# Transformer block: cross-attention, residual, normalisation and integer-quantized gated feed-forward

A Trainium2 kernel in raw Bass, and a series of changes to it. Each change is traced through the code, then its result is given.

`Chain` collects instructions into one queue per engine; `add` returns a token (semaphore, count), and a later instruction that lists the token waits for that count unless its engine has already waited for it. Attention over 32 row tiles forms most of its products from high and low parts of each operand, and the residual rows `x1` are stored to `out` while the normalised rows go to `n2d`. The feed-forward part runs 8 batches of 11 chunks: PE writes the gate product to a QO bank and the up product to an SP bank, chosen by `n % 2` (the first half of the last chunk goes to PTP), ACT applies Silu into one of three `sil` slots, and DVE forms `h` and its largest absolute value in `hmx`. `whole_scale` then reduces `hmx` to one scale, `quant_h` writes integers into `hq`, and `down_part` and `down_out` form the rows that are added to `out`.

## The inputs

The reference program's inputs, by name, type and shape:

~~~text
x: float32 [8, 512, 512]
ctx_768: float32 [8, 77, 384]
L0_xattn_Wq: float32 [512, 512]
L0_xattn_Wk: float32 [384, 512]
L0_xattn_Wv: float32 [384, 512]
L0_xattn_Wo: float32 [512, 512]
L0_xattn_bo: float32 [512]
L0_ffn_clip_x: float32 [1]
L0_ffn_clip_down: float32 [1]
L0_ffn_w_gate: float32 [1408, 512]
L0_ffn_w_up: float32 [1408, 512]
L0_ffn_w_down: float32 [512, 1408]
~~~

## The kernel

This version passes the check below. Parts that the changes do not touch are left out, as marked.

~~~python
import concourse.bass as bass
from concourse import mybir
from contextlib import ExitStack
class Chain:
    def __init__(self, nc, ctx):
        self.nc, self.ctx = nc, ctx
        self.sems, self.count = {}, {}
        self.queue = {k: [] for k in ("pe", "act", "dve", "pool", "sp")}
        self.seen = {k: {} for k in self.queue}
    def add(self, engine, fn, waits=(), sig=None, by=1):
        need = []
        for tok in waits:
            if tok is None:
                continue
            name, value = tok
            if self.seen[engine].get(name, 0) < value:
                self.seen[engine][name] = value
                need.append((self.sems[name], value))
        sem = None
        if sig is not None:
            if sig not in self.sems:
                self.sems[sig] = self.ctx.enter_context(self.nc.semaphore(sig))
                self.count[sig] = 0
            sem = self.sems[sig]
            self.count[sig] += by
        self.queue[engine].append((need, fn, sem, by))
        return (sig, self.count[sig]) if sig is not None else None
    def dma(self, engine, out, in_, waits, sig):
        f32, f32r = mybir.dt.float32, mybir.dt.float32r
        out, in_ = (v.bitcast(f32) if v.dtype == f32r else v for v in (out, in_))
        return self.add(engine, lambda e: e.dma_start(out, in_), waits, sig, 16)
    def dma_turn(self, out, in_, waits, sig):
        return self.add("sp", lambda e: e.dma_start_transpose(out, in_), waits, sig, 16)
    def dma_add(self, out, in_, waits, sig):
        return self.add("pool", lambda e: e.dma_start(out, in_, accum_op=mybir.AluOpType.add), waits, sig, 16)
    def run(self, engine, e):
        for need, fn, sem, by in self.queue[engine]:
            for s, v in need:
# ... lines 39 to 42 left out
class Tokens(dict):
    def get(self, key):
        return None if isinstance(key, int) and key < 0 else self[key]
def block_kernel(nc, x, xT, ctxT, Wq, Wk, Wv, Wo, bo, clip_x, clip_h, w_gate, w_up, w_down, out):
    f32, f32r, bf16 = mybir.dt.float32, mybir.dt.float32r, mybir.dt.bfloat16
    ALU, ACT, AX = mybir.AluOpType, mybir.ActivationFunctionType, mybir.AxisListType
    NB, L, H, D, I = 8, 77, 8, 512, 1408
    NT, NI = 32, 11
    HL = H * L
    MAGIC = 12582912.0
    EPS = 1e-5
    DEPTH = 6
    ctx = ExitStack()
    with ctx:
        c = Chain(nc, ctx)
        add, dma = c.add, c.dma
        def sb(stack, name, shape, dt=f32):
            return stack.enter_context(nc.sbuf_tensor(name, shape, dt))
        def dram(name, shape, dt):
            return nc.dram_tensor(name, shape, dt, kind="Internal").ap()
        vd = dram("v_halves", (NB * L, 2, D), f32)
        out_v = out.rearrange("(t p) d -> t p d", p=128)
        n2d = dram("n2_rows", (NT, 128, D), f32)
        wgud = dram("wgu_ints", (2 * I, D), bf16)
        wdd = dram("wd_ints", (D, I), bf16)
        hd = dram("h_spill", (2, 128, NI * 512), f32)
        identF = sb(ctx, "identF", [128, 128])
        identB = sb(ctx, "identB", [128, 128], bf16)
        ones = sb(ctx, "ones", [128, 128])
        bob = sb(ctx, "bob", [128, D])
        sdb = sb(ctx, "sdb", [128, D])
        r8 = sb(ctx, "r8", [128, NT])
        va = sb(ctx, "va", [128, NT])
        vb = sb(ctx, "vb", [128, NT])
        r2 = sb(ctx, "r2", [128, NT])
        mr2 = sb(ctx, "mr2", [128, NT])
        mhalf = sb(ctx, "mhalf", [128, 1])
        magic = sb(ctx, "magic", [128, 1])
        amx = sb(ctx, "amx", [128, NT])
        hmx = sb(ctx, "hmx", [128, NB * NI + 1])
        mv1 = sb(ctx, "mv1", [128, NT, 2])
        mv2 = sb(ctx, "mv2", [128, NT, 2])
        bn1 = sb(ctx, "bn1", [128, 2, 6])
        bn2 = sb(ctx, "bn2", [128, 2, 6])
        wmx = sb(ctx, "wmx", [128, 26])
        wsc = sb(ctx, "wsc", [128, 26])
        wiv = sb(ctx, "wiv", [128, 26])
        fsc = sb(ctx, "fsc", [128, 22])
        mx8 = sb(ctx, "mx8", [128, 2, H])
        sm8 = sb(ctx, "sm8", [128, 2, H])
        rs8 = sb(ctx, "rs8", [128, 2, H])
        clips = sb(ctx, "clips", [128, 2])
        sge = sb(ctx, "sge", [128, 2])
        sgp = sb(ctx, "sgp", [128, 2])
# ... lines 97 to 105 left out
        XR = 9
# ... lines 107 to 122 left out
        UR = 3
        RR = 4
        P = sb(late, "P", [128, UR, HL])
        PN = sb(late, "PN", [128, 2, 640])
# ... lines 127 to 143 left out
        SR = 3
# ... lines 145 to 148 left out
        QO = ctx.enter_context(nc.psum_tensor("QO", [128, 1024], f32))
        SP = ctx.enter_context(nc.psum_tensor("SP", [128, 1024], f32))
        PTP = ctx.enter_context(nc.psum_tensor("PTP", [128, 1024], f32))
        WOP = ctx.enter_context(nc.psum_tensor("WOP", [128, 512], f32))
        MI = ctx.enter_context(nc.psum_tensor("MI", [128, 512], f32))
        state = {"use": 0, "banks": [QO[:, 0:512], QO[:, 512:1024]], "free": [(), ()]}
        def three(ps, pairs):
            def fn(e):
                n = len(pairs)
                for i, (lh, ll, rh, rl) in enumerate(pairs):
                    e.matmul(ps, lh, rh, start=(i == 0), stop=False)
                    e.matmul(ps, lh, rl, start=False, stop=False)
                    m = e.matmul(ps, ll, rh, start=False, stop=(i == n - 1))
                return m
            return fn
        def qo_bank(pairs_of, width, rows, waits):
            at = state["use"] % len(state["banks"])
            state["use"] += 1
            bank = state["banks"][at][0:rows, 0:width]
            return at, bank, add("pe", three(bank, pairs_of), [*state["free"][at], *waits], "qo_mm")
        def qo_product(pairs_of, width, rows, waits, outs, out_waits):
            at, bank, t = qo_bank(pairs_of, width, rows, waits)
            for k, (view, hi, lo) in enumerate(outs(bank)):
                th = add("act", lambda e, a=hi, b=view: e.activation(a, b, ACT.Copy), [t, *out_waits],
                         "qo_hi")
                tl = add("dve", lambda e, a=lo, b=view, h_=hi: e.tensor_tensor(
# ... lines 175 to 177 left out
            return last
        def copy(engine, dst, src, waits, sig):
            if engine == "act":
                return add("act", lambda e: e.activation(dst, src, ACT.Copy), waits, sig)
            return add(engine, lambda e: e.tensor_copy(dst, src), waits, sig)
        def less(engine, dst, a, b, waits, sig):
            return add(engine, lambda e: e.tensor_tensor(dst, a, b.bitcast(f32), ALU.subtract), waits, sig)
        ctx_v = ctxT.rearrange("(k p) n -> k p n", p=128)
        wk_v = Wk.rearrange("(k p) n -> k p n", p=128)
        wq_v = Wq.rearrange("(k p) n -> p k n", p=128)
        t_lk = {}
        def load_k(k):
            dma("sp", ctr[:, k, :], ctx_v[k], [], f"ld_k{k}")
            t_lk[k] = dma("act", wkr[:, k, :], wk_v[k], [], f"ld_k{k}")
        load_k(0)
        dma("sp", wqr[:, 0:2, :], wq_v[:, 0:2, :], [], "ld_wq")
        t_wq = dma("act", wqr[:, 2:4, :], wq_v[:, 2:4, :], [], "ld_wq")
        load_k(1)
        load_k(2)
        xT_v = xT.rearrange("(k p) n -> p k n", p=128)
        def load_xT(b, waits):
            return dma("sp", xTr[:, :, :], xT_v[:, :, b * 512:(b + 1) * 512], waits, "ld_xT")
        t_xT = {0: load_xT(0, [])}
        t_wv = dma("sp", wvr[:, :, :], Wv.rearrange("(k p) n -> p k n", p=128), [], "ld_wv")
        x_v = x.rearrange("(t p) d -> t p d", p=128)
        t_xn = Tokens()
        def load_xn(n, waits):
            t_xn[n] = dma("sp", xn[:, n % XR, :], x_v[n], waits, f"ld_xn{n % XR}")
        load_xn(0, [])
        t_wo = dma("sp", wor[:, :, :], Wo.rearrange("(k p) n -> p k n", p=128), [], "ld_wo")
        for n in range(1, 4):
            load_xn(n, [])
        t_bo = dma("sp", bob[:, :], bo.partition_broadcast(128), [], "ld_bo")
        dma("sp", clips[:, 0:1], clip_x.partition_broadcast(128), [], "ld_clip")
        t_clip = dma("sp", clips[:, 1:2], clip_h.partition_broadcast(128), [], "ld_clip")
        t_ones = add("pool", lambda e: e.memset(ones[:, :], 1.0), [], "c_one")
        t_kz = add("pool", lambda e: e.memset(kst[:, :, :, :], 0.0), [], "c_kz")
        t_mh = add("pool", lambda e: e.memset(mhalf[:, :], -0.5), [], "c_mh")
        t_mg = add("pool", lambda e: e.memset(magic[:, :], MAGIC), [], "c_mg")
        t_id = []
        for m in (identF, identB):
            t = add("pool", lambda e, m=m: e.memset(m[:, :], 0.0), [], "c_id")
            t_id.append(add("pool", lambda e, m=m: e.affine_select(
                out=m[:, :], in_=m[:, :], compare_op=ALU.not_equal, fill=1.0, base=0,
# ... lines 222 to 224 left out
        def split_k(k):
            t_ch[k] = copy("act", cts[:, 0, k, :], ctr[:, k, :], [t_lk[k]], "sp_hi")
            t_kh[k] = copy("act", wks[:, 0, k, :], wkr[:, k, :], [t_lk[k]], "sp_hi")
            t_cl[k] = less("dve", cts[:, 1, k, :], ctr[:, k, :], cts[:, 0, k, :], [t_ch[k]], "sp_lo")
            t_kw[k] = less("dve", wks[:, 1, k, :], wkr[:, k, :], wks[:, 0, k, :], [t_kh[k]], "sp_lo")
        k_banks = [QO[:, 0:512], QO[:, 512:1024], SP[:, 0:512], SP[:, 512:1024], PTP[:, 0:512],
                   PTP[:, 512:1024], MI[:, :], WOP[:, :]]
        def k_mm(m, k, which, waits):
            half, j = m // 4, m % 4
            s = slice(half * 308, half * 308 + 308)
            w = slice(j * 128, j * 128 + 128)
            def fn(e):
                for i in which:
                    r = e.matmul(k_banks[m][:, 0:308], wks[:, int(i == 1), k, w], cts[:, int(i == 2), k, s],
                                 start=(k == 0 and i == 0), stop=(k == 2 and i == 1))
                return r
            return add("pe", fn, waits, "qo_mm")
        def warm_up(e):
            for _ in range(12):
                m = e.matmul(WOP[:, 0:128], ones[:, :], ones[:, :], start=True, stop=True)
            return m
# ... lines 246 to 263 left out
        def centre(k):
            t_wqc[k] = add("dve", lambda e: e.scalar_tensor_tensor(
                out=wqr[:, k, :], in0=WOP[:, :], scalar=-1.0 / D, in1=wqr[:, k, :],
                op0=ALU.mult, op1=ALU.add), [t_cs], "wq_c")
        def split_wq(k, engine):
            t_wqh[k] = copy("act", wqs[:, 0, k, :], wqr[:, k, :], [t_wqc[k]], "sp_hi")
            if engine is not None:
                t_wql[k] = less(engine, wqs[:, 1, k, :], wqr[:, k, :], wqs[:, 0, k, :], [t_wqh[k]],
                                "wq_lo_" + engine)
        def first_xT(k):
            t_xh0[k] = copy("act", xTs[:, 0, k, :], xTr[:, k, :], [t_xT[0]], "xT_hi")
        def first_lo(k):
            t_xl[k] = less("dve", xTs[:, 1, k, :], xTr[:, k, :], xTs[:, 0, k, :], [t_xh0[k]], "xT_lo_dve")
# ... lines 277 to 327 left out
        def split_hi(b, k):
            t_xhs[b, k] = copy("act", xTs[:, 0, k, :], xTr[:, k, :], [t_xT[b], t_qh[b - 1, 3]], "xT_hi")
        def split_lo(b, k, engine="pool"):
            t = less(engine, xTs[:, 1, k, :], xTr[:, k, :], xTs[:, 0, k, :], [t_xhs[b, k]],
                     "xT_lo_" + engine)
            t_xTs[b] = [u for u in (t_xTs[b] if b in t_xTs else []) if u[0] != t[0]] + [t]
# ... lines 334 to 341 left out
                    def fn(e, k=k):
                        e.matmul(bank, pairs[k][0], pairs[k][2], start=(k == 0), stop=False)
                        e.matmul(bank, pairs[k][0], pairs[k][3], start=False, stop=False)
                        return e.matmul(bank, pairs[k][1], pairs[k][2], start=False, stop=(k == 3))
# ... lines 346 to 353 left out
        def load_vb(b):
            waits = [t_v[(b * L + L - 1) // 128], t_v[b * L // 128], t_PV.get(b - 1), t_vb["zero"]]
            for half in range(2):
                c0 = half * 64
# ... lines 358 to 366 left out
        def S_bank(n):
            return QO if n == 30 else SP
# ... lines 369 to 377 left out
            def fn(e):
                for j in range(4):
                    o = S_bank(n)[:, (j // 2) * 512 + (j % 2) * 154:(j // 2) * 512 + (j % 2) * 154 + 154]
                    m = e.matmul(o, qs[:, b % 2, j, w], kst[:, b, j, :], start=(j % 2 == 0), stop=True,
                                 skip_group_check=True)
                return m
            t_S[n] = add("pe", fn, [t_q[b], *t_kl, *free], "S_mm")
        def S4(n):
            return S_bank(n)[:, :].rearrange("p (a c) -> p a c", a=2)[:, :, 0:308].rearrange(
                "p a (h l) -> p a h l", h=4)
        t_mx, t_ag1, t_sum, t_rec = [Tokens() for _ in range(4)]
        def soft_max(n):
            mx = mx8[:, n % 2, :].rearrange("p (a h) -> p a h", a=2)
            t_mx[n] = add("dve", lambda e: e.reduce_max(mx, S4(n), AX.X), [t_S[n], t_sub.get(n - 2)],
                          "sm_max")
        def soft_sub(n):
            u = P[:, n % UR, 0:HL].rearrange("p (a h l) -> p a h l", a=2, h=4)
            mb = mx8[:, n % 2, :].rearrange("p (a h) -> p a h", a=2).unsqueeze(3).broadcast_to(
                [128, 2, 4, L])
            t_sub[n] = add("dve", lambda e: e.tensor_tensor(u, S4(n), mb, ALU.subtract),
                           [t_mx[n], t_norm.get(n - UR), t_wkl, t_ctxl], "sm_sub")
        def soft_exp(n):
            t_exp[n] = add("act", lambda e: e.activation(P[:, n % UR, 0:HL], P[:, n % UR, 0:HL], ACT.Exp,
                                                         scale=r8[:, n:n + 1]),
                           [t_sub[n], t_r8[n]], "sm_exp")
        def soft_sum(n):
            u = P[:, n % UR, 0:HL].rearrange("p (h l) -> p h l", h=H)
            t_sum[n] = add("dve", lambda e: e.reduce_sum(sm8[:, n % 2, :], u, AX.X), [t_exp[n]], "sm_sum")
        def soft_rec(n):
            t_rec[n] = add("dve", lambda e: e.reciprocal(rs8[:, n % 2, :], sm8[:, n % 2, :]),
                           [t_sum[n], t_norm.get(n - 2)], "sm_rec")
# ... lines 409 to 415 left out
        def PT_bank(n):
            return QO if n == 30 else PTP
        def PT(n):
            free = t_sub[30] if n == 30 else t_pl[29] if n == 31 else t_pl.get(n - 1)
            def fn(e):
                for k in range(5):
                    m = e.transpose(PT_bank(n)[:, k * 128:k * 128 + 128], PN[:, n % 2, k * 128:k * 128 + 128],
                                    identF[:, :])
                return m
            t_PT[n] = add("pe", fn, [t_norm[n], free, t_pz, t_idF, *t_kl], "PT")
        def PT_src(n):
            return PT_bank(n)[:, 0:640].rearrange("p (k c) -> p k c", k=5)
        def PT_high(n):
            b, t = n // 4, n % 4
            w = slice(t * 128, t * 128 + 128)
            t_ph[n] = copy("act", pts[:, 0, :, w], PT_src(n), [t_PT[n], t_PV.get(b - 1), t_wol, t_wvl], "PT_hi")
        def PT_low(n):
            w = slice(n % 4 * 128, n % 4 * 128 + 128)
            t_pl[n] = less("dve", pts[:, 1, :, w], PT_src(n), pts[:, 0, :, w], [t_ph[n]], "PT_lo")
# ... lines 435 to 444 left out
            def fn(e):
                for i, (hv, hp) in enumerate(((0, 0), (0, 1), (1, 0))):
                    for j in range(4):
                        q = slice(32 * j, 32 * j + 32)
                        m = e.matmul(banks[j][1], vbd[q, hv, 4, :], pts[q, hp, 4, :], start=(i == 0), stop=False)
                return m
            add("pe", fn, [t_pl[4 * b + 3], t_vb[b], *(t for bank in banks for t in bank[2])], "qo_mm")
        def PV(b, j):
            at, bank, _ = pv_at[b][j]
            def fn(e):
                e.matmul(bank, vbd[:, 0, j, :], pts[:, 0, j, :], start=False, stop=False)
                e.matmul(bank, vbd[:, 0, j, :], pts[:, 1, j, :], start=False, stop=False)
                return e.matmul(bank, vbd[:, 1, j, :], pts[:, 0, j, :], start=False, stop=True)
            t_PV[b] = add("pe", fn, [], "qo_mm")
            hi, lo = os_[:, 0, j, :], os_[:, 1, j, :]
            waits = [t_Wo.get(4 * b - 1)] + t_flat
            th = add("act", lambda e: e.activation(hi, bank, ACT.Copy), [t_PV[b], *waits], "qo_hi")
            t_oss[b, j] = add("dve", lambda e: e.tensor_tensor(lo, bank, hi.bitcast(f32), ALU.subtract),
                              [th, *waits], "qo_lo")
            if j < 2:
                state["free"][at] = (t_oss[b, j],)
        def wo_bank(n):
            return {30: PTP[:, 0:512], 31: SP[:, 0:512]}.get(n, (WOP, MI)[n % 2][:, :])
        def wo(n):
# ... lines 469 to 471 left out
            for j in range(4):
                def fn(e, j=j):
                    e.matmul(wo_bank(n), os_[:, 0, j, w], wos[:, 0, j, :], start=(j == 0), stop=False)
                    e.matmul(wo_bank(n), os_[:, 0, j, w], wos[:, 1, j, :], start=False, stop=False)
                    return e.matmul(wo_bank(n), os_[:, 1, j, w], wos[:, 0, j, :], start=False,
                                    stop=(j == 3))
                t_Wo[n] = add("pe", fn, [t_oss[b, j] if b == 7 else t_oss[b, 1], t_wol, free, t_c], "Wo_mm")
        def first_stats(n):
            t_bn1[n] = add("dve", lambda e: e.bn_stats(out=bn1[:, n % 2, :], in_=xn[:, n % XR, :]),
                           [t_xn[n]], "st1")
        def first_aggr(n):
            t_ag1[n] = add("dve", lambda e: e.bn_aggr(out=mv1[:, n, :], in_=bn1[:, n % 2, :]),
                           [t_bn1[n]], "ag1")
        def first_scale(n):
            t1 = add("pool", lambda e: e.tensor_scalar(va[:, n:n + 1], mv1[:, n, 1:2], EPS, 64.0,
                                                       ALU.add, ALU.mult), [t_ag1[n]], "va")
            t_r8[n] = add("pool", lambda e: e.tensor_tensor(r8[:, n:n + 1], va[:, n:n + 1], mhalf[:, :],
                                                            ALU.pow), [t1, t_mh], "r8")
        def first_bias(n):
            t_xb[n] = add("pool", lambda e: e.tensor_tensor(xn[:, n % XR, :], xn[:, n % XR, :],
                                                            bob[:, :], ALU.add), [t_bn1[n], t_bo], "xb")
        def residual(n, engine="dve"):
            k = n % RR
            t_x1[n] = add(engine, lambda e: e.tensor_tensor(x1[:, k, :], wo_bank(n), xn[:, n % XR, :],
                                                           ALU.add),
                          [t_Wo[n], t_xb[n], t_x1s.get(n - RR), t_n2.get(n - RR)] + t_flat, "x1" if engine == "dve" else "x1_p")
            t_x1s[n] = dma("sp", out_v[n], x1[:, k, :], [t_x1[n]], f"st_x1_{k}")
        def second_stats(n):
            t_st2[n] = add("dve", lambda e: e.bn_stats(out=bn2[:, n % 2, :], in_=x1[:, n % RR, :]),
                           [t_x1[n]], "st2")
        def second_aggr(n):
            t_mv2[n] = add("dve", lambda e: e.bn_aggr(out=mv2[:, n, :], in_=bn2[:, n % 2, :]), [t_st2[n]],
                           "ag2")
        def second_scale(n):
            t1 = add("pool", lambda e: e.tensor_scalar(vb[:, n:n + 1], mv2[:, n, 1:2], EPS, 1.0,
                                                       ALU.add, ALU.mult), [t_mv2[n]], "vb")
            t2 = add("pool", lambda e: e.tensor_tensor(r2[:, n:n + 1], vb[:, n:n + 1], mhalf[:, :],
                                                       ALU.pow), [t1, t_mh], "r2")
            t_r2[n] = add("pool", lambda e: e.tensor_scalar(mr2[:, n:n + 1], mv2[:, n, 0:1],
                                                            r2[:, n:n + 1], -1.0, ALU.mult, ALU.mult),
                          [t2], "mr2")
        def normed(n):
            k = n % RR
            t_n2[n] = add("act", lambda e: e.activation(n2[:, k, :], x1[:, k, :], ACT.Identity,
                                                        bias=mr2[:, n:n + 1], scale=r2[:, n:n + 1]),
                          [t_r2[n], t_n2s.get(n - RR), t_am.get(n - RR)], "n2")
            t_n2s[n] = dma("sp", n2d[n], n2[:, k, :], [t_n2[n]], f"st_n2_{k}")
        def largest(n):
            t_am[n] = add("dve", lambda e: e.tensor_reduce(amx[:, n:n + 1], n2[:, n % RR, :], AX.X,
                                                           ALU.max, apply_absolute_value=True),
                          [t_n2[n]], "amx")
        def last_normed(n):
            k = n % RR
            t_n2[n] = add("dve", lambda e: e.tensor_scalar(n2[:, k, :], x1[:, k, :], mv2[:, n, 0:1], r2[:, n:n + 1],
                                                           ALU.subtract, ALU.mult),
                          [t_r2[n], t_n2s[n - RR], t_am[n - RR]], "n2_d")
            t_n2s[n] = dma("sp", n2d[n], n2[:, k, :], [t_n2[n]], f"st_n2_{k}")
# ... lines 529 to 532 left out
        W_ORDER = [*range(22)]
        for at, tile in ((4, 22), (8, 23), (12, 24), (16, 25)):
            W_ORDER.insert(at, tile)
        def w_row(i):
            i = W_ORDER[i]
            return (wg_v[i], 4) if i < 11 else (wu_v[i - 11], 4) if i < 22 else (wd_v[i - 22], NI)
        def w_load(i):
            src, n = w_row(i)
            t_wr[i] = dma("sp", wraw[:, i % 2, 0:n * 128], src, [t_wb.get(i - 2), t_wol, t_wvl],
                          f"ld_w{i % 2}")
        def w_top(i):
            v = wraw[:, i % 2, 0:w_row(i)[1] * 128]
            t_wmx[i] = add("dve", lambda e: e.tensor_reduce(wmx[:, i:i + 1], v, AX.X, ALU.max,
                                                            apply_absolute_value=True), [t_wr[i]], "w_mx")
        def w_scale(i):
            at = W_ORDER[i]
            t_wsc[i] = add("dve", lambda e: e.tensor_scalar_mul(wsc[:, at:at + 1], wmx[:, i:i + 1],
                                                                1.0 / 127.0), [t_wmx[i]], "w_sc")
        def w_inverse(i):
            t_wiv[i] = add("dve", lambda e: e.reciprocal(
                wiv[:, i:i + 1], wsc[:, W_ORDER[i]:W_ORDER[i] + 1]), [t_wsc[i]],
                           "w_iv")
        def w_round(i):
            n = w_row(i)[1]
            v = wraw[:, i % 2, 0:n * 128]
            t_wy[i] = add("act", lambda e: e.activation(v, v, ACT.Identity, bias=magic[:, :],
                                                        scale=wiv[:, i:i + 1]), [t_wiv[i], t_mg], "w_y")
# ... lines 560 to 608 left out
        DEFER = (1, 2)
# ... lines 610 to 613 left out
            def when(key, fn, *args):
                if on[key]:
                    fn(*args)
            def x_in():
                if s + 4 >= XR and s + 4 < NT:
                    load_xn(s + 4, [t_x1.get(s + 4 - XR)])
            def turned():
                PT(s)
                PT_high(s)
# ... lines 623 to 775 left out
        def load_n2(b, waits):
            for tt in range(4):
                t_nl[b, tt] = dma("sp", n2b[:, b % 2, tt, :], n2d[4 * b + tt], waits, f"ld_n2b{b % 2}{tt}")
        def load_wgu(k):
            c.dma_turn(wgu[:, :].rearrange("p (k n) -> p k n", k=4)[:, k, :], wgud[:, k * 128:k * 128 + 128],
                     [t_qh[7, 3], t_ws[24], t_ws[25]], "ld_wgu")
        def last_batch():
            def second(n):
                second_stats(n)
                second_aggr(n)
                second_scale(n)
# ... lines 787 to 889 left out
        def spread_scale(e):
            for r in range(4):
                m = e.matmul(QO[:, 512 + r * 128:640 + r * 128], ones[:, :], wraw[:, 0, r * 128:r * 128 + 128],
                             start=True, stop=True)
            return m
        t = add("pe", spread_scale, [t_dg, t_oss[7, 1]], "sd_mm")
        t_sdb = copy("act", sdb[:, :], QO[:, 512:1024], [t], "sdb")
        def keep_clock(n):
            def fn(e):
                for _ in range(n):
                    m = e.matmul(WOP[:, 0:128], ones[:, :], ones[:, :], start=True, stop=True)
                return m
            add("pe", fn, [t_x1[30]])
        def whole_scale(which, src, diag, diag_waits, waits, ahead, behind):
            keep_clock(ahead)
            a = add("dve", lambda e: e.tensor_reduce(gcol[:, which:which + 1], src, AX.X, ALU.max), waits,
                    "g_col")
            a = add("dve", lambda e: e.tensor_scalar_mul(diag, identF[:, :], gcol[:, which:which + 1]),
                    [a, *diag_waits], "g_dg")
            a = add("pe", lambda e: e.matmul(MI[:, 0:128], ones[:, :], diag, start=True, stop=True),
                    [a], "g_mm")
            keep_clock(behind)
            a = add("dve", lambda e: e.reduce_max(gtop[:, which:which + 1], MI[:, 0:128], AX.X), [a],
                    "g_top")
            a = add("dve", lambda e: e.tensor_scalar(g2[:, which, 0:1], gtop[:, which:which + 1],
                                                     sg[:, which:which + 1], 1.0 / 127.0, ALU.mult,
                                                     ALU.mult), [a, t_sg], "g_out")
            return add("dve", lambda e: e.reciprocal(g2[:, which, 1:2], g2[:, which, 0:1]), [a], "g_out")
        t_g1 = whole_scale(0, amx[:, :], wraw[:, 1, 0:128], [t_wb[25], t_ws[25]],
                           [("amx", c.count["amx"])], 20, 14)
        flown = [t_x1s[n] for n in range(28, 32)] + [t_n2s[n] for n in range(28, 32)]
        t_wdl = c.dma_turn(wd[:, :, :], wdd, flown + [t_g1, t_sdb, t_ws[24], t_ws[25]], "ld_wd")
        PB = PTP[:, :].bitcast(bf16)
        t_q1, t_q2, t_qt, t_nT, t_g, t_u, t_sil, t_h, t_hm = [Tokens() for _ in range(9)]
        t_qd = Tokens()
        t_xy = Tokens()
        def quant_y(b, tt):
            v = n2b[:, b % 2, tt, :]
            if b == 0 and tt == 0:
                t_xy[4 * b + tt] = add("dve", lambda e: e.tensor_scalar(
                    v, v, g2[:, 0, 1:2], MAGIC, ALU.mult, ALU.add), [t_nl[b, tt], t_g1], "x_y0")
            else:
                t_xy[4 * b + tt] = add("act", lambda e: e.activation(
                    v, v, ACT.Identity, bias=magic[:, :], scale=g2[:, 0, 1:2]), [t_nl[b, tt], t_g1], "x_y")
        def quant_top(b, tt):
            n = 4 * b + tt
            t_q1[n] = add("dve", lambda e: e.tensor_scalar(qb[:, tt, :], n2b[:, b % 2, tt, :], -MAGIC,
                                                           127.0, ALU.add, ALU.min),
                          [t_xy[n], t_qt.get(n - 4), t_g1], "x_q")
        def quant_low(b, tt):
            n = 4 * b + tt
            t_qd[n] = add("dve", lambda e: e.tensor_scalar_max(qb[:, tt, :], qb[:, tt, :], -128.0),
                          [t_q1[n]], "x_q2")
        def turn(b, tt, engine="act"):
            n = 4 * b + tt
            def fn(e):
                for k in range(4):
                    m = e.transpose(PB[:, (n % 2) * 1024 + k * 128:(n % 2) * 1024 + k * 128 + 128],
                                    qb[:, tt, k * 128:k * 128 + 128], identB[:, :])
                return m
            t_qt[n] = add("pe", fn, [t_qd[n], t_nT.get(n - 2)], "x_tr")
            t_nT[n] = copy(engine, nT[:, b % 2, tt, :, :],
                           PB[:, (n % 2) * 1024:(n % 2) * 1024 + 512].rearrange("p (k c) -> p k c", k=4),
                           [t_qt[n], t_u.get((b - 2) * NI + NI - 1), t_g1],
                           "x_T_" + engine)
        def turn_group(b):
            t = c.dma_turn(nT[:, b % 2].rearrange("p t k c -> p (t k) c"), qb[:, :, :].rearrange("p t d -> p (t d)"),
                           [t_qd[4 * b + 3], t_u.get((b - 2) * NI + NI - 1)], "x_turn")
            for tt in range(4):
                t_qt[4 * b + tt] = t_nT[4 * b + tt] = t
        def ffn(b, ic):
            n = b * NI + ic
            wv_ = wgu[:, :].rearrange("p (k n) -> p k n", k=4)
            gp = QO[:, (n % 2) * 512:(n % 2) * 512 + 512]
            up = SP[:, (n % 2) * 512:(n % 2) * 512 + 512]
            def prod(ps, col):
                def fn(e):
                    for k in range(4):
                        m = e.matmul(ps, wv_[:, k, col:col + 128], nT[:, b % 2, :, k, :], start=(k == 0),
                                     stop=(k == 3))
                    return m
                return fn
            if n > 1:
                t_g[n] = add("pe", prod(gp, ic * 128), [t_nT[4 * b + 2], t_nT[4 * b + 3], t_sil[n - 2]], "g_mm1")
                t_u[n] = add("pe", prod(up, I + ic * 128), [t_h[n - 2]], "u_mm")
            t_sil[n] = add("act", lambda e: e.activation(sil[:, n % SR, :], gp, ACT.Silu,
                                                         scale=fsc[:, ic:ic + 1]),
                           [t_g[n], t_fs, t_h.get(n - SR)], "silu")
            hv = h[:, b % DEPTH, ic, :]
            t_h[n] = add("dve", lambda e: e.scalar_tensor_tensor(
                out=hv, in0=up, scalar=fsc[:, 11 + ic:12 + ic], in1=sil[:, n % SR, :], op0=ALU.mult,
                op1=ALU.mult), [t_u[n], t_sil[n], t_sp.get(b - DEPTH)] + (flown if b == 4 else []), "h")
            t_hm[n] = add("dve", lambda e: e.tensor_reduce(hmx[:, n:n + 1], hv, AX.X, ALU.max,
                                                           apply_absolute_value=True), [t_h[n]], "hmx")
        def last_chunk():
            n, b, ic = NB * NI - 1, NB - 1, NI - 1
            wv_ = wgu[:, :].rearrange("p (k n) -> p k n", k=4)
            for half in range(2):
                w = slice(half * 256, half * 256 + 256)
                at = (n % 2) * 512
                gp = QO[:, at:at + 256] if half else PTP[:, 0:256]
                up = SP[:, at:at + 256] if half else PTP[:, 512:768]
                for ps, col, into in ((gp, ic * 128, t_g), (up, I + ic * 128, t_u)):
                    def fn(e, ps=ps, col=col, half=half):
                        for k in range(4):
                            m = e.matmul(ps, wv_[:, k, col:col + 128], nT[:, b % 2, 2 * half:2 * half + 2, k, :],
                                         start=(k == 0), stop=(k == 3))
                        return m
                    into[n] = add("pe", fn, [t_nT[4 * b + 3], t_nT[3]] + ([t_sil[n - 2], t_h[n - 2]] if half else []),
                                  "g_mm1" if into is t_g else "u_mm")
                sv = sil[:, n % SR, w]
                t_sil[n] = add("act", lambda e, sv=sv, gp=gp: e.activation(sv, gp, ACT.Silu, scale=fsc[:, ic:ic + 1]),
                               [t_g[n], t_h[n - SR]], "silu")
                hv = h[:, b % DEPTH, ic, w]
                t_h[n] = add("dve", lambda e, hv=hv, up=up, sv=sv: e.scalar_tensor_tensor(
                    out=hv, in0=up, scalar=fsc[:, 11 + ic:12 + ic], in1=sv, op0=ALU.mult, op1=ALU.mult),
                             [t_u[n], t_sil[n], t_sp[b - DEPTH]], "h")
                t_hm[n] = add("dve", lambda e, hv=hv, at=n + half: e.tensor_reduce(
                    hmx[:, at:at + 1], hv, AX.X, ALU.max, apply_absolute_value=True), [t_h[n]], "hmx")
        def first_rows(tt):
            wv_ = wgu[:, :].rearrange("p (k n) -> p k n", k=4)
            w = slice(tt * 128, tt * 128 + 128)
            for ic in range(2):
                for bank, col, into in ((QO, ic * 128, t_g), (SP, I + ic * 128, t_u)):
                    def fn(e, bank=bank, col=col, ic=ic):
                        for k in range(4):
                            m = e.matmul(bank[:, ic * 512:ic * 512 + 512][:, w], wv_[:, k, col:col + 128],
                                         nT[:, 0, tt, k, :], start=(k == 0), stop=(k == 3))
                        return m
                    into[ic] = add("pe", fn, [t_nT[tt], t_wgu, t_sdb], "g_mm1" if into is t_g else "u_mm")
        t_sp = Tokens()
        for tt in (0, 1, 2):
            quant_y(0, tt)
        for tt in (0, 1, 2):
            quant_top(0, tt)
            quant_low(0, tt)
        turn(0, 0, "act")
        turn(0, 1, "dve")
        first_rows(0)
        quant_y(0, 3)
        turn(0, 2, "act")
        first_rows(1)
        quant_top(0, 3)
        quant_low(0, 3)
        turn(0, 3, "dve")
        t_fs = add("dve", lambda e: e.tensor_scalar_mul(fsc[:, :], wsc[:, 0:22], g2[:, 0, 0:1]),
                   [t_g1], "fsc")
        first_rows(2)
        first_rows(3)
        for b in range(NB):
            for ic in range(NI):
                if (b, ic) == (NB - 1, NI - 1):
                    last_chunk()
                    continue
                ffn(b, ic)
                if b + 1 < NB and ic in (0, 2, 4, 6):
                    quant_y(b + 1, ic // 2)
                    quant_top(b + 1, ic // 2)
                    quant_low(b + 1, ic // 2)
                if b + 1 < NB and ic == 6:
                    turn_group(b + 1)
            if b + 2 < NB:
                load_n2(b + 2, [t_q1[4 * b + 3]] + [t_n2s[4 * (b + 2) + tt] for tt in range(4)])
            if b < 2:
                t_sp[b] = dma("sp", hd[b], h[:, b, :, :].rearrange("p k n -> p (k n)"),
                              [t_h[b * NI + NI - 1]], f"st_h{b}")
        t_g2 = whole_scale(1, hmx[:, :], bob[:, 0:128], [t_am[31]], [("hmx", c.count["hmx"])], 8, 14)
        hq = wgu[:, :].rearrange("p (r k n) -> p r k n", r=2, k=NI)
        xo = n2b[:, :, :, :].rearrange("p a t n -> p (a t) n")
        order = [2, 3, 4, 5, 6, 7, 0, 1]
        where = {b: b % DEPTH for b in range(2, 8)}
        where[0], where[1] = 2, 3
        t_back, t_hy, t_hq, t_dn, t_om, t_oa, t_xl1, t_os = [Tokens() for _ in range(8)]
        LAST = (30, 31)
        def load_x1(m):
            n = 4 * order[m // 4] + m % 4
            t_xl1[m] = dma("sp", xo[:, 6 + m - LAST[0], :], out_v[n], [t_x1s[n], t_q1[31]], f"ld_x1b{m}")
        for m in LAST:
            load_x1(m)
        parts_of, done, halfway = {}, {}, []
        def quant_h(i, p):
            b = order[i]
            k0, k1 = parts_of[i][p]
            hv = h[:, where[b], k0:k1, :]
            qv = hq[:, i % 2, k0:k1, :]
            if i == 0 and p == 0:
                a = add("dve", lambda e: e.tensor_scalar(hv, hv, g2[:, 1, 1:2], MAGIC, ALU.mult, ALU.add),
                        [t_g2], "h_y0")
            else:
                a = add("act", lambda e: e.activation(hv, hv, ACT.Identity, bias=magic[:, :],
                                                      scale=g2[:, 1, 1:2]),
                        [t_g2] + ([t_back[b, p]] if b < 2 else []), "h_y")
            a = add("dve", lambda e: e.tensor_scalar(qv, hv, -MAGIC, 127.0, ALU.add, ALU.min),
                    [a, t_dn.get(4 * (i - 2) + 3)], "h_q")
            finish_h()
            halfway.append((i, p, qv, a))
        def finish_h():
            if halfway:
                i, p, qv, a = halfway.pop()
                done[i, p] = add("dve", lambda e: e.tensor_scalar_max(qv, qv, -128.0), [a], "h_q2")
        def load_h(i, p):
            k0, k1 = parts_of[NB - 1][p]
            t_back[i, p] = dma("sp", h[:, where[i], k0:k1, :].rearrange("p k n -> p (k n)"),
                               hd[i][:, k0 * 512:k1 * 512], [done[i, len(parts_of[i]) - 1], t_sp[i]],
                               f"ld_h{i}{p}")
        down_bank = [QO[:, 0:512], QO[:, 512:1024], SP[:, 0:512], SP[:, 512:1024], PTP[:, 0:512],
                     PTP[:, 512:1024], WOP[:, :], MI[:, :]]
        def down_part(i, tt, p):
            m = 4 * i + tt
            ps = down_bank[m % 8]
            k0, k1 = parts_of[i][p]
            def fn(e):
                for k in range(k0, k1):
                    mm = e.matmul(ps, hq[:, i % 2, k, tt * 128:tt * 128 + 128], wd[:, k, :],
                                  start=(k == 0), stop=(k == NI - 1))
                return mm
            t_dn[m] = add("pe", fn, [done[i, p], t_wdl, t_om.get(m - 8), t_g2], "dn_mm")
        def down_out(i, tt):
            m = 4 * i + tt
            n = 4 * order[i] + tt
            ps = down_bank[m % 8]
            t_dn[m] = ("dn_mm", c.count["dn_mm"]) if i else t_dn[m]
            so = m % 6
            t_om[m] = add("dve", lambda e: e.tensor_tensor(xo[:, so, :], ps, sdb[:, :], ALU.mult),
                          [t_dn[m], t_sds, t_os.get(m - 6), t_q1[31]], "o_m")
            if m in LAST:
                t_oa[m] = add("dve", lambda e: e.tensor_tensor(xo[:, so, :], xo[:, so, :], xo[:, 6 + m - LAST[0], :],
                                                               ALU.add), [t_om[m], t_xl1[m]], "o_a")
                t_os[m] = dma("sp", out_v[n], xo[:, so, :], [t_oa[m]], f"st_p{m % 6}")
            else:
                t_os[m] = c.dma_add(out_v[n], xo[:, so, :], [t_om[m], t_x1s[n]], f"st_o{m % 6}")
        for i in range(NB):
            parts_of[i] = [(k, k + 1) for k in range(NI)] if i == 0 else [(0, 3), (3, 6), (6, 9),
                                                                                  (9, 11)]
        for p in range(NI):
            quant_h(0, p)
            if p == 0:
                finish_h()
            if p == 3:
                t_sds = add("dve", lambda e: e.tensor_scalar_mul(sdb[:, :], sdb[:, :], g2[:, 1, 0:1]),
                            [t_g2, t_sdb], "sds")
        quant_h(1, 0)
        for p in range(NI):
            for tt in range(4):
                down_part(0, tt, p)
        quant_h(1, 1)
        for i in range(NB):
            for tt in range(4):
                if i + 1 < NB and (i > 0 or tt < 2):
                    quant_h(i + 1, tt if i else tt + 2)
                    if (i, tt) == (0, 1) or (i > 0 and tt == 3):
                        finish_h()
                if i > 0:
                    for p in range(4):
                        down_part(i, tt, p)
                down_out(i, tt)
                if 1 <= i <= 4 and tt % 2 == 1:
                    load_h((i - 1) // 2, 2 * ((i - 1) % 2) + tt // 2)
        every = [(k, v) for k, v in c.count.items() if k.startswith("st_")]
        c.add("sp", lambda e: None, every)
        block = ctx.enter_context(nc.Block())
        @block.sync
        def _(e):
            c.run("sp", e)
        @block.gpsimd
        def _(e):
            c.run("pool", e)
        @block.scalar
        def _(e):
            c.run("act", e)
        @block.vector
        def _(e):
            c.run("dve", e)
        @block.tensor
        def _(e):
            c.run("pe", e)
def kernel(**inputs):
# ... lines 1167 to 1181 left out
    args = [nc.dram_tensor(k, a.shape, mb.dt.from_np(a.dtype), kind="ExternalInput").ap()
            for k, a in arrays.items()]
    args.append(nc.dram_tensor("out_0", (4096, 512), mb.dt.float32, kind="ExternalOutput").ap())
# ... lines 1185 to 1188 left out
~~~

## The check

Each version is built for the chip and then run in the instruction-level simulator with its race detector on. The run must end, and the outputs must be finite and agree with the reference within bounds. A version can fail by a data race (a PSUM bank conflict among them), a semaphore race, a deadlock, NaN or inf, wrong values, a read of memory that it has not written, or a refusal by the build. The simulator fills memory that was never written with NaN and refuses most reads of bytes that still belong to an earlier tile.

## Change 1, to the kernel above

~~~diff
--- before.py
+++ after.py
@@ -986,16 +986,15 @@
             wv_ = wgu[:, :].rearrange("p (k n) -> p k n", k=4)
             for half in range(2):
                 w = slice(half * 256, half * 256 + 256)
-                at = (n % 2) * 512
-                gp = QO[:, at:at + 256] if half else PTP[:, 0:256]
-                up = SP[:, at:at + 256] if half else PTP[:, 512:768]
+                gp = QO[:, (n % 2) * 512:(n % 2) * 512 + 512][:, w]
+                up = SP[:, (n % 2) * 512:(n % 2) * 512 + 512][:, w]
                 for ps, col, into in ((gp, ic * 128, t_g), (up, I + ic * 128, t_u)):
                     def fn(e, ps=ps, col=col, half=half):
                         for k in range(4):
                             m = e.matmul(ps, wv_[:, k, col:col + 128], nT[:, b % 2, 2 * half:2 * half + 2, k, :],
                                          start=(k == 0), stop=(k == 3))
                         return m
-                    into[n] = add("pe", fn, [t_nT[4 * b + 3], t_nT[3]] + ([t_sil[n - 2], t_h[n - 2]] if half else []),
+                    into[n] = add("pe", fn, [t_nT[4 * b + 3], t_sil[n - 2], t_h[n - 2]],
                                   "g_mm1" if into is t_g else "u_mm")
                 sv = sil[:, n % SR, w]
                 t_sil[n] = add("act", lambda e, sv=sv, gp=gp: e.activation(sv, gp, ACT.Silu, scale=fsc[:, ic:ic + 1]),
@@ -1063,7 +1062,7 @@
         LAST = (30, 31)
         def load_x1(m):
             n = 4 * order[m // 4] + m % 4
-            t_xl1[m] = dma("sp", xo[:, 6 + m - LAST[0], :], out_v[n], [t_x1s[n], t_q1[31]], f"ld_x1b{m}")
+            t_xl1[m] = dma("sp", sil[:, m - LAST[0], :], out_v[n], [t_x1s[n], t_h[NB * NI - 1]], f"ld_x1b{m}")
         for m in LAST:
             load_x1(m)
         parts_of, done, halfway = {}, {}, []
@@ -1083,6 +1082,8 @@
                     [a, t_dn.get(4 * (i - 2) + 3)], "h_q")
             finish_h()
             halfway.append((i, p, qv, a))
+            if (i, p) == (0, NI - 1) or i == 1:
+                finish_h()
         def finish_h():
             if halfway:
                 i, p, qv, a = halfway.pop()
@@ -1104,42 +1105,72 @@
                                   start=(k == 0), stop=(k == NI - 1))
                 return mm
             t_dn[m] = add("pe", fn, [done[i, p], t_wdl, t_om.get(m - 8), t_g2], "dn_mm")
+        def down_last(tt):
+            at = {}
+            for half, ps in ((0, down_bank[7]), (1, down_bank[3])):
+                w = slice(256 * half, 256 * half + 256)
+                def fn(e, ps=ps, w=w):
+                    for k in range(NI):
+                        mm = e.matmul(ps[:, w], hq[:, (NB - 1) % 2, k, tt * 128:tt * 128 + 128], wd[:, k, w],
+                                      start=(k == 0), stop=(k == NI - 1))
+                    return mm
+                t = add("pe", fn, [done[NB - 1, 3], t_om[23], t_om[27]], "dn_mm")
+                at[half] = ps[:, w], w, t
+            return at
         def down_out(i, tt):
             m = 4 * i + tt
             n = 4 * order[i] + tt
             ps = down_bank[m % 8]
-            t_dn[m] = ("dn_mm", c.count["dn_mm"]) if i else t_dn[m]
-            so = m % 6
+            so = m % 8
+            if m == 31:
+                for half, (view, w, t) in down_last(tt).items():
+                    a = add("dve", lambda e, view=view, w=w: e.tensor_tensor(xo[:, so, w], view, sdb[:, w], ALU.mult),
+                            [t, t_sds, t_os[m - 8]], "o_m")
+                    a = add("dve", lambda e, w=w: e.tensor_tensor(xo[:, so, w], xo[:, so, w], sil[:, 1, w], ALU.add),
+                            [a, t_xl1[m]], "o_a")
+                    t_os[m] = dma("sp", out_v[n][:, w], xo[:, so, w], [a], "st_p1")
+                return
             t_om[m] = add("dve", lambda e: e.tensor_tensor(xo[:, so, :], ps, sdb[:, :], ALU.mult),
-                          [t_dn[m], t_sds, t_os.get(m - 6), t_q1[31]], "o_m")
+                          [t_dn[m], t_sds, t_os.get(m - 8), t_q1[31]], "o_m")
             if m in LAST:
-                t_oa[m] = add("dve", lambda e: e.tensor_tensor(xo[:, so, :], xo[:, so, :], xo[:, 6 + m - LAST[0], :],
+                t_oa[m] = add("dve", lambda e: e.tensor_tensor(xo[:, so, :], xo[:, so, :], sil[:, 0, :],
                                                                ALU.add), [t_om[m], t_xl1[m]], "o_a")
-                t_os[m] = dma("sp", out_v[n], xo[:, so, :], [t_oa[m]], f"st_p{m % 6}")
+                t_os[m] = dma("sp", out_v[n], xo[:, so, :], [t_oa[m]], "st_p0")
             else:
-                t_os[m] = c.dma_add(out_v[n], xo[:, so, :], [t_om[m], t_x1s[n]], f"st_o{m % 6}")
+                t_os[m] = c.dma_add(out_v[n], xo[:, so, :], [t_om[m], t_x1s[n]], f"st_o{m % 8}")
         for i in range(NB):
             parts_of[i] = [(k, k + 1) for k in range(NI)] if i == 0 else [(0, 3), (3, 6), (6, 9),
                                                                                   (9, 11)]
         for p in range(NI):
             quant_h(0, p)
             if p == 0:
-                finish_h()
-            if p == 3:
                 t_sds = add("dve", lambda e: e.tensor_scalar_mul(sdb[:, :], sdb[:, :], g2[:, 1, 0:1]),
                             [t_g2, t_sdb], "sds")
         quant_h(1, 0)
-        for p in range(NI):
-            for tt in range(4):
-                down_part(0, tt, p)
+        PART_MAJOR = 3
+        def down_parts(i):
+            for p in range(len(parts_of[i])):
+                for tt in range(4):
+                    down_part(i, tt, p)
+        down_parts(0)
         quant_h(1, 1)
         for i in range(NB):
+            if 0 < i < PART_MAJOR:
+                down_parts(i)
+            if 0 < i < PART_MAJOR:
+                for p in range(3):
+                    quant_h(i + 1, p)
             for tt in range(4):
-                if i + 1 < NB and (i > 0 or tt < 2):
-                    quant_h(i + 1, tt if i else tt + 2)
-                    if (i, tt) == (0, 1) or (i > 0 and tt == 3):
+                if i == 0 and tt < 2:
+                    quant_h(1, tt + 2)
+                if 0 < i < PART_MAJOR and tt == 2:
+                    quant_h(i + 1, 3)
+                    finish_h()
+                if PART_MAJOR <= i < NB - 1:
+                    quant_h(i + 1, tt)
+                    if tt == 3:
                         finish_h()
-                if i > 0:
+                if i >= PART_MAJOR and (i, tt) != (NB - 1, 3):
                     for p in range(4):
                         down_part(i, tt, p)
                 down_out(i, tt)
~~~

The change computes both halves of last_chunk in one QO bank and one SP bank, lands the x1 rows in sil, cycles eight xo slots, splits the last down product, and reorders the quant_h and down_part work. Two things are to be checked: whether chunk n - 2's reads of those banks finish before last_chunk's first-half matmuls, and whether sil[:, 0:2] has had its last read before load_x1 fills it.

`n` is 87 in `last_chunk`, so `n % 2` is 1 and both halves use the banks `QO[:, 512:1024]` and `SP[:, 512:1024]`. Chunk 85 used them before: its silu reads QO and its `h` instruction reads SP. Both halves now list `t_sil[n - 2], t_h[n - 2]`, so those reads end first.

`load_x1` waits for `t_h[NB * NI - 1]`, the second half's token, whose count includes every earlier `h` increment. `sil[:, 0]` is last read by chunk 87 (87 % 3 = 0) and `sil[:, 1]` by chunk 85, so both reads are covered.

The halves themselves remain. Half 1 lists the same tokens as half 0, which `add` drops as seen, so PE runs on and writes `QO[:, 768:1024]` while the silu of half 0 reads `QO[:, 512:768]`. No PE wait names that silu. The Trainium skill's page "PSUM — Partial Sum Buffer" states that two engines on one bank and quadrant collide even at disjoint columns. SP has the same gap against `h`, met later because `h` waits for silu.

Verdict: it fails with a data race.

Result: the version failed with a data race.

~~~text
PsumBankConflict: PSUM bank conflict (core 0): Activation READ(QO) and the earlier PE WRITE(QO) both use PSUM bank 1, partitions 0-31, and nothing orders them: the earlier instruction is PE instruction #2189 and engine Activation is only synchronized with PE instructions through #2181. Two engines may not access one 2048-byte PSUM bank within the same 32-partition quadrant at the same time, reads included and whether or not their bytes overlap (here partitions 0-127 on PE and 0-127 on Activation): the bank is one single-ported RAM per partition and the hardware does not arbitrate. On trn2 the NEFF runs to completion and NRT reports TRAINIUM_NC_ERROR_TYPE_PSUM_COLLISION (NRT_EXEC_COMPLETED_WITH_ERR, code 1004), a colliding read can return corrupted data and a colliding Activation or DVE write is mostly dropped; measured for every pairing of a PE write, an Activation read or write and a DVE read or write in one block, clean across quadrants and across banks. Order the two with a semaphore wait, or put them on different banks. (neuron-cc's scheduler fences such pairs, in a pass concourse does not run; Tile serializes the accesses to each PSUM bank.)
[cut]
~~~

## Change 2, to the kernel above

~~~diff
--- before.py
+++ after.py
@@ -79,7 +79,7 @@
         mhalf = sb(ctx, "mhalf", [128, 1])
         magic = sb(ctx, "magic", [128, 1])
         amx = sb(ctx, "amx", [128, NT])
-        hmx = sb(ctx, "hmx", [128, NB * NI + 1])
+        hmx = sb(ctx, "hmx", [128, NB * NI])
         mv1 = sb(ctx, "mv1", [128, NT, 2])
         mv2 = sb(ctx, "mv2", [128, NT, 2])
         bn1 = sb(ctx, "bn1", [128, 2, 6])
@@ -916,7 +916,7 @@
                                                      ALU.mult), [a, t_sg], "g_out")
             return add("dve", lambda e: e.reciprocal(g2[:, which, 1:2], g2[:, which, 0:1]), [a], "g_out")
         t_g1 = whole_scale(0, amx[:, :], wraw[:, 1, 0:128], [t_wb[25], t_ws[25]],
-                           [("amx", c.count["amx"])], 20, 14)
+                           [("amx", c.count["amx"])], 14, 14)
         flown = [t_x1s[n] for n in range(28, 32)] + [t_n2s[n] for n in range(28, 32)]
         t_wdl = c.dma_turn(wd[:, :, :], wdd, flown + [t_g1, t_sdb, t_ws[24], t_ws[25]], "ld_wd")
         PB = PTP[:, :].bitcast(bf16)
@@ -981,31 +981,6 @@
                 op1=ALU.mult), [t_u[n], t_sil[n], t_sp.get(b - DEPTH)] + (flown if b == 4 else []), "h")
             t_hm[n] = add("dve", lambda e: e.tensor_reduce(hmx[:, n:n + 1], hv, AX.X, ALU.max,
                                                            apply_absolute_value=True), [t_h[n]], "hmx")
-        def last_chunk():
-            n, b, ic = NB * NI - 1, NB - 1, NI - 1
-            wv_ = wgu[:, :].rearrange("p (k n) -> p k n", k=4)
-            for half in range(2):
-                w = slice(half * 256, half * 256 + 256)
-                at = (n % 2) * 512
-                gp = QO[:, at:at + 256] if half else PTP[:, 0:256]
-                up = SP[:, at:at + 256] if half else PTP[:, 512:768]
-                for ps, col, into in ((gp, ic * 128, t_g), (up, I + ic * 128, t_u)):
-                    def fn(e, ps=ps, col=col, half=half):
-                        for k in range(4):
-                            m = e.matmul(ps, wv_[:, k, col:col + 128], nT[:, b % 2, 2 * half:2 * half + 2, k, :],
-                                         start=(k == 0), stop=(k == 3))
-                        return m
-                    into[n] = add("pe", fn, [t_nT[4 * b + 3], t_nT[3]] + ([t_sil[n - 2], t_h[n - 2]] if half else []),
-                                  "g_mm1" if into is t_g else "u_mm")
-                sv = sil[:, n % SR, w]
-                t_sil[n] = add("act", lambda e, sv=sv, gp=gp: e.activation(sv, gp, ACT.Silu, scale=fsc[:, ic:ic + 1]),
-                               [t_g[n], t_h[n - SR]], "silu")
-                hv = h[:, b % DEPTH, ic, w]
-                t_h[n] = add("dve", lambda e, hv=hv, up=up, sv=sv: e.scalar_tensor_tensor(
-                    out=hv, in0=up, scalar=fsc[:, 11 + ic:12 + ic], in1=sv, op0=ALU.mult, op1=ALU.mult),
-                             [t_u[n], t_sil[n], t_sp[b - DEPTH]], "h")
-                t_hm[n] = add("dve", lambda e, hv=hv, at=n + half: e.tensor_reduce(
-                    hmx[:, at:at + 1], hv, AX.X, ALU.max, apply_absolute_value=True), [t_h[n]], "hmx")
         def first_rows(tt):
             wv_ = wgu[:, :].rearrange("p (k n) -> p k n", k=4)
             w = slice(tt * 128, tt * 128 + 128)
@@ -1038,9 +1013,6 @@
         first_rows(3)
         for b in range(NB):
             for ic in range(NI):
-                if (b, ic) == (NB - 1, NI - 1):
-                    last_chunk()
-                    continue
                 ffn(b, ic)
                 if b + 1 < NB and ic in (0, 2, 4, 6):
                     quant_y(b + 1, ic // 2)
@@ -1124,8 +1096,6 @@
         for p in range(NI):
             quant_h(0, p)
             if p == 0:
-                finish_h()
-            if p == 3:
                 t_sds = add("dve", lambda e: e.tensor_scalar_mul(sdb[:, :], sdb[:, :], g2[:, 1, 0:1]),
                             [t_g2, t_sdb], "sds")
         quant_h(1, 0)
~~~

The change removes last_chunk so that ffn handles the final chunk whole, narrows hmx by a column, shortens one keep_clock, and scales sdb after the first quant_h in place of a finish_h. Two things are to be checked: whether every column of hmx is written before whole_scale reduces it, and whether ffn's waits protect the QO and SP banks and the h slot for the final chunk.

`ffn` runs for all 8 × 11 pairs, with `n` from 0 to 87, and each call writes `hmx[:, n:n + 1]` and adds one to the semaphore `hmx`. The narrowed tensor has `NB * NI` = 88 columns, so each is written once. `whole_scale` waits for `("hmx", c.count["hmx"])`, a count of 88, before it reduces them.

The final chunk has `n` = 87 and uses `QO[:, 512:1024]` and `SP[:, 512:1024]`, last used by chunk 85. Its gate matmul waits for `t_sil[n - 2]`, the read of QO, and its up matmul for `t_h[n - 2]`, the read of SP. Slot 87 % 3 = 0 of `sil` is guarded by `t_h.get(n - SR)`, chunk 84. The `h` slot is 7 % 6 = 1, and `t_sp.get(b - DEPTH)` is `t_sp[1]`, the store that empties it.

Without the early `finish_h()`, `quant_h(0, 1)` closes part 0 and `quant_h(1, 0)` closes part 10, so every `done[0, p]` exists before `down_part` reads it. `t_sds` keeps its waits, and `keep_clock` writes only WOP.

Verdict: it passes the check.

Result: the version passed the check.

## Change 3, on top of change 2

~~~diff
--- before.py
+++ after.py
@@ -969,48 +969,32 @@
                                      stop=(k == 3))
                     return m
                 return fn
-            if n > 1:
-                t_g[n] = add("pe", prod(gp, ic * 128), [t_nT[4 * b + 2], t_nT[4 * b + 3], t_sil[n - 2]], "g_mm1")
-                t_u[n] = add("pe", prod(up, I + ic * 128), [t_h[n - 2]], "u_mm")
+            t_g[n] = add("pe", prod(gp, ic * 128), [t_nT[4 * b + 2], t_nT[4 * b + 3], t_wgu, t_sdb, t_sil.get(n - 2)], "g_mm1")
+            t_u[n] = add("pe", prod(up, I + ic * 128), [t_h.get(n - 2)], "u_mm")
             t_sil[n] = add("act", lambda e: e.activation(sil[:, n % SR, :], gp, ACT.Silu,
                                                          scale=fsc[:, ic:ic + 1]),
-                           [t_g[n], t_fs, t_h.get(n - SR)], "silu")
+                           [t_g[n], t_fs, t_h.get(n - SR)] + flown, "silu")
             hv = h[:, b % DEPTH, ic, :]
             t_h[n] = add("dve", lambda e: e.scalar_tensor_tensor(
                 out=hv, in0=up, scalar=fsc[:, 11 + ic:12 + ic], in1=sil[:, n % SR, :], op0=ALU.mult,
-                op1=ALU.mult), [t_u[n], t_sil[n], t_sp.get(b - DEPTH)] + (flown if b == 4 else []), "h")
+                op1=ALU.mult), [t_u[n], t_sil[n], t_sp.get(b - DEPTH)], "h")
             t_hm[n] = add("dve", lambda e: e.tensor_reduce(hmx[:, n:n + 1], hv, AX.X, ALU.max,
                                                            apply_absolute_value=True), [t_h[n]], "hmx")
-        def first_rows(tt):
-            wv_ = wgu[:, :].rearrange("p (k n) -> p k n", k=4)
-            w = slice(tt * 128, tt * 128 + 128)
-            for ic in range(2):
-                for bank, col, into in ((QO, ic * 128, t_g), (SP, I + ic * 128, t_u)):
-                    def fn(e, bank=bank, col=col, ic=ic):
-                        for k in range(4):
-                            m = e.matmul(bank[:, ic * 512:ic * 512 + 512][:, w], wv_[:, k, col:col + 128],
-                                         nT[:, 0, tt, k, :], start=(k == 0), stop=(k == 3))
-                        return m
-                    into[ic] = add("pe", fn, [t_nT[tt], t_wgu, t_sdb], "g_mm1" if into is t_g else "u_mm")
         t_sp = Tokens()
-        for tt in (0, 1, 2):
+        for tt in (0, 2, 1, 3):
             quant_y(0, tt)
-        for tt in (0, 1, 2):
+        for tt in (0, 1):
             quant_top(0, tt)
+        for tt in (0, 1):
             quant_low(0, tt)
-        turn(0, 0, "act")
-        turn(0, 1, "dve")
-        first_rows(0)
-        quant_y(0, 3)
-        turn(0, 2, "act")
-        first_rows(1)
-        quant_top(0, 3)
-        quant_low(0, 3)
-        turn(0, 3, "dve")
+        for tt in (2, 3):
+            quant_top(0, tt)
+        for tt in (2, 3):
+            quant_low(0, tt)
         t_fs = add("dve", lambda e: e.tensor_scalar_mul(fsc[:, :], wsc[:, 0:22], g2[:, 0, 0:1]),
                    [t_g1], "fsc")
-        first_rows(2)
-        first_rows(3)
+        for tt in range(4):
+            turn(0, tt, "dve" if tt == 3 else "act")
         for b in range(NB):
             for ic in range(NI):
                 ffn(b, ic)
~~~

The change drops first_rows so that ffn also multiplies chunks 0 and 1, reorders the first batch's quantizing and turning, and moves the flown waits from h at b == 4 to every silu. Two things are to be checked: whether h at b == 4 still follows the stores in flown, and whether the waits on t_nT[2] and t_nT[3] cover all four row tiles of nT for batch 0.

Every silu now lists `flown`. The silu of chunk 0 is the first silu on ACT and carries those waits; `add` drops them afterwards as seen. `h` at `b == 4` waits for `t_sil[n]`, `n` from 44, and that silu stands behind chunk 0's on ACT, whose queue is strict FIFO by the Trainium skill's page "TensorE: Matmul & The Clock Gate". So `h` still follows the eight stores. Those were queued on SP before any silu and need none, so the wait closes no circle.

Turns 0, 1 and 2 now copy on ACT and add to `x_T_act`; turn 3 copies on DVE. `t_nT[2]` is therefore count 3 of `x_T_act`, which needs all three copies, and `t_nT[3]` is the one count of `x_T_dve`. Together they cover the four row tiles.

Chunks 0 and 1 also wait for `t_wgu` and `t_sdb`, as `first_rows` did. `t_sil.get(n - 2)` and `t_h.get(n - 2)` give None at negative keys, and each up matmul follows its gate matmul on PE. `quant_top` still ends with row tile 3, so `t_q1[3]` counts all four.

Verdict: it passes the check.

Result: the version passed the check.

## Change 4, to the kernel above

~~~diff
--- before.py
+++ after.py
@@ -986,9 +986,8 @@
             wv_ = wgu[:, :].rearrange("p (k n) -> p k n", k=4)
             for half in range(2):
                 w = slice(half * 256, half * 256 + 256)
-                at = (n % 2) * 512
-                gp = QO[:, at:at + 256] if half else PTP[:, 0:256]
-                up = SP[:, at:at + 256] if half else PTP[:, 512:768]
+                gp = QO[:, (n % 2) * 512:(n % 2) * 512 + 512][:, w]
+                up = SP[:, (n % 2) * 512:(n % 2) * 512 + 512][:, w]
                 for ps, col, into in ((gp, ic * 128, t_g), (up, I + ic * 128, t_u)):
                     def fn(e, ps=ps, col=col, half=half):
                         for k in range(4):
@@ -1063,7 +1062,7 @@
         LAST = (30, 31)
         def load_x1(m):
             n = 4 * order[m // 4] + m % 4
-            t_xl1[m] = dma("sp", xo[:, 6 + m - LAST[0], :], out_v[n], [t_x1s[n], t_q1[31]], f"ld_x1b{m}")
+            t_xl1[m] = dma("sp", sil[:, m - LAST[0], :], out_v[n], [t_x1s[n], t_h[NB * NI - 1]], f"ld_x1b{m}")
         for m in LAST:
             load_x1(m)
         parts_of, done, halfway = {}, {}, []
@@ -1083,6 +1082,8 @@
                     [a, t_dn.get(4 * (i - 2) + 3)], "h_q")
             finish_h()
             halfway.append((i, p, qv, a))
+            if (i, p) == (0, NI - 1) or i == 1:
+                finish_h()
         def finish_h():
             if halfway:
                 i, p, qv, a = halfway.pop()
@@ -1104,42 +1105,72 @@
                                   start=(k == 0), stop=(k == NI - 1))
                 return mm
             t_dn[m] = add("pe", fn, [done[i, p], t_wdl, t_om.get(m - 8), t_g2], "dn_mm")
+        def down_last(tt):
+            at = {}
+            for half, ps in ((0, down_bank[7]), (1, down_bank[3])):
+                w = slice(256 * half, 256 * half + 256)
+                def fn(e, ps=ps, w=w):
+                    for k in range(NI):
+                        mm = e.matmul(ps[:, w], hq[:, (NB - 1) % 2, k, tt * 128:tt * 128 + 128], wd[:, k, w],
+                                      start=(k == 0), stop=(k == NI - 1))
+                    return mm
+                t = add("pe", fn, [done[NB - 1, 3], t_om[23], t_om[27]], "dn_mm")
+                at[half] = ps[:, w], w, t
+            return at
         def down_out(i, tt):
             m = 4 * i + tt
             n = 4 * order[i] + tt
             ps = down_bank[m % 8]
-            t_dn[m] = ("dn_mm", c.count["dn_mm"]) if i else t_dn[m]
-            so = m % 6
+            so = m % 8
+            if m == 31:
+                for half, (view, w, t) in down_last(tt).items():
+                    a = add("dve", lambda e, view=view, w=w: e.tensor_tensor(xo[:, so, w], view, sdb[:, w], ALU.mult),
+                            [t, t_sds, t_os[m - 8]], "o_m")
+                    a = add("dve", lambda e, w=w: e.tensor_tensor(xo[:, so, w], xo[:, so, w], sil[:, 1, w], ALU.add),
+                            [a, t_xl1[m]], "o_a")
+                    t_os[m] = dma("sp", out_v[n][:, w], xo[:, so, w], [a], "st_p1")
+                return
             t_om[m] = add("dve", lambda e: e.tensor_tensor(xo[:, so, :], ps, sdb[:, :], ALU.mult),
-                          [t_dn[m], t_sds, t_os.get(m - 6), t_q1[31]], "o_m")
+                          [t_dn[m], t_sds, t_os.get(m - 8), t_q1[31]], "o_m")
             if m in LAST:
-                t_oa[m] = add("dve", lambda e: e.tensor_tensor(xo[:, so, :], xo[:, so, :], xo[:, 6 + m - LAST[0], :],
+                t_oa[m] = add("dve", lambda e: e.tensor_tensor(xo[:, so, :], xo[:, so, :], sil[:, 0, :],
                                                                ALU.add), [t_om[m], t_xl1[m]], "o_a")
-                t_os[m] = dma("sp", out_v[n], xo[:, so, :], [t_oa[m]], f"st_p{m % 6}")
+                t_os[m] = dma("sp", out_v[n], xo[:, so, :], [t_oa[m]], "st_p0")
             else:
-                t_os[m] = c.dma_add(out_v[n], xo[:, so, :], [t_om[m], t_x1s[n]], f"st_o{m % 6}")
+                t_os[m] = c.dma_add(out_v[n], xo[:, so, :], [t_om[m], t_x1s[n]], f"st_o{m % 8}")
         for i in range(NB):
             parts_of[i] = [(k, k + 1) for k in range(NI)] if i == 0 else [(0, 3), (3, 6), (6, 9),
                                                                                   (9, 11)]
         for p in range(NI):
             quant_h(0, p)
             if p == 0:
-                finish_h()
-            if p == 3:
                 t_sds = add("dve", lambda e: e.tensor_scalar_mul(sdb[:, :], sdb[:, :], g2[:, 1, 0:1]),
                             [t_g2, t_sdb], "sds")
         quant_h(1, 0)
-        for p in range(NI):
-            for tt in range(4):
-                down_part(0, tt, p)
+        PART_MAJOR = 3
+        def down_parts(i):
+            for p in range(len(parts_of[i])):
+                for tt in range(4):
+                    down_part(i, tt, p)
+        down_parts(0)
         quant_h(1, 1)
         for i in range(NB):
+            if 0 < i < PART_MAJOR:
+                down_parts(i)
+            if 0 < i < PART_MAJOR:
+                for p in range(3):
+                    quant_h(i + 1, p)
             for tt in range(4):
-                if i + 1 < NB and (i > 0 or tt < 2):
-                    quant_h(i + 1, tt if i else tt + 2)
-                    if (i, tt) == (0, 1) or (i > 0 and tt == 3):
+                if i == 0 and tt < 2:
+                    quant_h(1, tt + 2)
+                if 0 < i < PART_MAJOR and tt == 2:
+                    quant_h(i + 1, 3)
+                    finish_h()
+                if PART_MAJOR <= i < NB - 1:
+                    quant_h(i + 1, tt)
+                    if tt == 3:
                         finish_h()
-                if i > 0:
+                if i >= PART_MAJOR and (i, tt) != (NB - 1, 3):
                     for p in range(4):
                         down_part(i, tt, p)
                 down_out(i, tt)
~~~

The change places both halves of last_chunk in one QO bank and one SP bank, loads the x1 rows into sil, uses eight xo slots, splits the last down product, and reorders quant_h and down_part. Two things are to be checked: whether load_x1 fills sil only after its last reads, and whether chunk n - 2's reads of those QO and SP banks precede last_chunk's first-half matmuls.

`load_x1` fills `sil[:, 0, :]` and `sil[:, 1, :]` after `t_h[NB * NI - 1]`. With `SR = 3`, slot 0 is last read by the `h` instructions of chunk 87 and slot 1 by that of chunk 85. The awaited count includes all their increments, so the fill follows the reads.

Chunk 85's silu reads the whole bank `QO[:, 512:1024]`. In `last_chunk`, `n` is 87, and the first half's `gp` is now `QO[:, 512:768]` where it was `PTP[:, 0:256]`. The waits did not move with it: `[t_sil[n - 2], t_h[n - 2]]` is still added only `if half`, so half 0 lists just `t_nT[4 * b + 3], t_nT[3]`. The last waits on PE before it, those of chunk 86, name `t_sil[84]` and `t_h[84]`.

So half 0's gate matmul can write that bank while, or before, silu 85 reads it: a bank collision, and the gate values of chunk 85 can be overwritten. SP has the same gap against `h` of chunk 85, and half 1 writes beside half 0's silu; both stand later in the queues.

Verdict: it fails with a data race.

Result: the version failed with a data race.

~~~text
PsumBankConflict: PSUM bank conflict (core 0): Activation READ(QO) and the earlier PE WRITE(QO) both use PSUM bank 1, partitions 0-31, and nothing orders them: the earlier instruction is PE instruction #2181 and engine Activation is only synchronized with PE instructions through #2165. Two engines may not access one 2048-byte PSUM bank within the same 32-partition quadrant at the same time, reads included and whether or not their bytes overlap (here partitions 0-127 on PE and 0-127 on Activation): the bank is one single-ported RAM per partition and the hardware does not arbitrate. On trn2 the NEFF runs to completion and NRT reports TRAINIUM_NC_ERROR_TYPE_PSUM_COLLISION (NRT_EXEC_COMPLETED_WITH_ERR, code 1004), a colliding read can return corrupted data and a colliding Activation or DVE write is mostly dropped; measured for every pairing of a PE write, an Activation read or write and a DVE read or write in one block, clean across quadrants and across banks. Order the two with a semaphore wait, or put them on different banks. (neuron-cc's scheduler fences such pairs, in a pass concourse does not run; Tile serializes the accesses to each PSUM bank.)
[cut]
~~~
